# A change to a kernel

A Trainium2 kernel in Tile for eight cores. Each change is traced through the code before it is run; then its result is given, and at the end why.

## The inputs

From the reference program:

~~~python
kernel_name = 'mk_seq_postln_d1_jaxref_r4_756a73'
~~~

The reference program's inputs, by name, type and shape, before any split over the cores:

~~~text
L0_attn_batch: bfloat16 [16, 1024, 256]
L0_attn_W_qkv: bfloat16 [256, 768]
L0_attn_u_qkv: bfloat16 [768]
L0_attn_sigma_qkv: bfloat16 [1]
L0_attn_W_proj: bfloat16 [256, 256]
L0_attn_u_proj: bfloat16 [256]
L0_attn_sigma_proj: bfloat16 [1]
L0_ffn_weight_fp8: bfloat16 [256, 256]
L0_ffn_bias: bfloat16 [256]
L0_ffn_input_scale: bfloat16 [1]
L0_ffn_weight_scale: bfloat16 [1]
~~~

## The kernel

This version passes the check below.

~~~python
import numpy as np
import concourse.bass as bass
from concourse.kernels.custom_comms.mesh import tile_mesh_allgather_device
from concourse import mybir
from concourse.libnrt import PhysicalAddress, get_dma_mask_from_physical, logical_to_physical_core_id
F32 = mybir.dt.float32
BF16 = mybir.dt.bfloat16
I32 = mybir.dt.int32
ALU = mybir.AluOpType
ACTF = mybir.ActivationFunctionType
P = 128
D = 256
HEADS = 16
SEQ = 1024
NB = 2
NT = SEQ // P
EPS = 1e-5
CHUNKS = [(0, 0, 4), (1, 0, 4), (0, 4, 4), (1, 4, 2), (1, 6, 1), (1, 7, 1)]
CAPS = (1, 2, 2)
PEW = "pe"
PELAT = 1.2
DVE_AHEAD = 0.9
def input_shard_spec():
    return {"L0_attn_batch": (("core_a", "core_b", "hbm"), None, None)}
def super_units(heads, qt0, nqt):
    units = []
    m = 2 if nqt == 4 else 4
    for i in range(0, len(heads), m):
        some = heads[i:i + m]
        full = [(h, kt, qt0 + j) for h in some for kt in range(qt0) for j in range(nqt)]
        rows = [[(h, qt0 + j, qt0 + q) for q in range(j, nqt)] for j in range(nqt) for h in some]
        if nqt == 4:
            rows = rows[0:2] + [rows[2] + rows[6], rows[3] + rows[7], rows[4] + rows[5]]
        stream = [blk for row in rows for blk in row] + full
        assert len(stream) % 4 == 0
        for c in range(0, len(stream), 4):
            segs = []
            for h, kt, qt in stream[c:c + 4]:
                if segs and segs[-1][0] == h and segs[-1][1] == kt and segs[-1][2] + segs[-1][3] == qt:
                    segs[-1][3] += 1
                else:
                    segs.append([h, kt, qt, 1])
            units.append(segs)
    return units
def kernel(tc, ins, outs):
    nc = tc.nc
    x = ins["L0_attn_batch"]
    out = outs[0]
    par_np = np.zeros((P, 8), np.float32)
    for p in range(P):
        par_np[p, p // 16] = 1.0
    par_d = nc.inline_tensor(par_np, name="par_c")
    import contextlib
    with contextlib.ExitStack() as st:
        cpool = st.enter_context(tc.tile_pool(name="const", bufs=1))
        work = st.enter_context(tc.tile_pool(name="work", bufs=2))
        ppool = st.enter_context(tc.tile_pool(name="pp", bufs=9))
        spsum = st.enter_context(tc.tile_pool(name="spsum", bufs=1, space=bass.MemoryType.PSUM))
        mpsum = st.enter_context(tc.tile_pool(name="mpsum", bufs=3, space=bass.MemoryType.PSUM))
        xs = cpool.tile([P, NB * NT, D], BF16, name="xs")
        ident = cpool.tile([P, P], BF16, name="ident")
        par = cpool.tile([P, 8], F32, name="par")
        wqkv = cpool.tile([P, 2, 3 * D], BF16, name="wqkv")
        uq = cpool.tile([1, 3 * D], BF16, name="uq")
        wp = cpool.tile([P, 2, D], BF16, name="wp")
        up = cpool.tile([P, D], BF16, name="up")
        wf = cpool.tile([P, 2, D], BF16, name="wf")
        bias = cpool.tile([P, D], BF16, name="bias")
        scal = cpool.tile([P, 4], BF16, name="scal")
        xsrc = x.rearrange("b (t p) d -> p (b t) d", p=P)
        wsrc = ins["L0_attn_W_qkv"].rearrange("(c p) d -> p c d", p=P)
        nc.scalar.dma_start(out=uq[:], in_=ins["L0_attn_u_qkv"][:].unsqueeze(0))
        nc.sync.dma_start(out=wqkv[:, 0, :], in_=wsrc[:, 0, :])
        nc.scalar.dma_start(out=wqkv[:, 1, :], in_=wsrc[:, 1, :])
        nc.sync.dma_start(out=xs[:, 0:4, :], in_=xsrc[:, 0:4, :])
        nc.sync.dma_start(out=par[:], in_=par_d[:, :])
        nc.sync.dma_start(out=scal[:, 0:1], in_=ins["L0_attn_sigma_qkv"][:].partition_broadcast(P))
        nc.gpsimd.memset(ident[:], 1.0)
        nc.gpsimd.affine_select(out=ident[:], in_=ident[:], pattern=[[1, P]], compare_op=ALU.is_equal, fill=0.0,
                                base=0, channel_multiplier=-1)
        warm = cpool.tile([P, 1], F32, name="warm")
        nc.vector.memset(warm[:], 0.0)
        nc.scalar.activation(warm[:], warm[:], ACTF.Exp)
        ones = cpool.tile([P, P], F32, name="ones")
        nc.vector.memset(ones[:], 1.0)
        nc.sync.dma_start(out=xs[:, 8:12, :], in_=xsrc[:, 8:12, :])
        nc.sync.dma_start(out=wp[:], in_=ins["L0_attn_W_proj"].rearrange("(c p) d -> p c d", p=P))
        nc.sync.dma_start(out=up[:], in_=ins["L0_attn_u_proj"][:].partition_broadcast(P))
        nc.sync.dma_start(out=scal[:, 1:2], in_=ins["L0_attn_sigma_proj"][:].partition_broadcast(P))
        nc.sync.dma_start(out=scal[:, 2:3], in_=ins["L0_ffn_input_scale"][:].partition_broadcast(P))
        nc.sync.dma_start(out=scal[:, 3:4], in_=ins["L0_ffn_weight_scale"][:].partition_broadcast(P))
        nc.sync.dma_start(out=wf[:], in_=ins["L0_ffn_weight_fp8"].rearrange("(c p) d -> p c d", p=P))
        nc.sync.dma_start(out=bias[:], in_=ins["L0_ffn_bias"][:].partition_broadcast(P))
        nc.sync.dma_start(out=xs[:, 4:8, :], in_=xsrc[:, 4:8, :])
        nc.sync.dma_start(out=xs[:, 12:16, :], in_=xsrc[:, 12:16, :])
        kT = cpool.tile([P, 8, 2, NB * SEQ], BF16, name="kT")
        flags = cpool.tile([P, 8, 1], F32, name="flags")
        recs = cpool.tile([P, NB * NT * HEADS], F32, name="recs")
        rec_pos = [0]
        zero = cpool.tile([P, 512], BF16, name="zero")
        nc.gpsimd.memset(zero[:], 0.0)
        kTz = kT[:].rearrange("p a g t -> p (a g) t")
        def clear_k(blk):
            kz = kT[:, :, 1, 0:512] if blk == 0 else kTz[:, :, blk * 512:(blk + 1) * 512]
            nc.sync.dma_start(out=kz, in_=zero[:].unsqueeze(1).to_broadcast([P, 8 if blk == 0 else 16, 512]))
        ones_b = cpool.tile([1, P], BF16, name="ones_b")
        nc.vector.memset(ones_b[:], 1.0)
        half = cpool.tile([P, 4], F32, name="half")
        nc.gpsimd.memset(half[:], 0.5)
        mhalf = cpool.tile([P, 4], F32, name="mhalf")
        nc.gpsimd.memset(mhalf[:], -0.5)
        xT = cpool.tile([P, 2, NB * SEQ], BF16, name="xT")
        qT = cpool.tile([P, 2, NB * SEQ], BF16, name="qT")
        v17 = cpool.tile([P, NB * NT, HEADS, 17], BF16, name="v17")
        nc.gpsimd.memset(v17[:, :, :, 16:17], 1.0)
        osb = cpool.tile([P, NB * NT, D], BF16, name="osb")
        every = [nc.dram_tensor(f"every{ci}", [P, 7, c[2], D], BF16) for ci, c in enumerate(CHUNKS)]
        def sigma(w, u, ncols, nm, pool, tag, act):
            wu = cpool.tile([P, 2], F32, name=f"wu_{nm}")
            for c in range(2):
                junk = work.tile([P, 3 * D], BF16, tag="junk", name="junk")
                nc.vector.scalar_tensor_tensor(
                    out=junk[:, :ncols], in0=w[:, c, :], scalar=1.0, in1=u,
                    op0=ALU.mult, op1=ALU.mult, accum_out=wu[:, c:c + 1])
            wub = cpool.tile([P, 2], BF16, name=f"wub_{nm}")
            nc.vector.tensor_copy(wub[:], wu[:])
            yield 0.2, 1.2, True
            nch = ncols // P
            ps = pool.tile([P, 512], F32, tag=tag, name="sig_ps")
            for j in range(nch):
                for c in range(2):
                    nc.tensor.matmul(ps[:, j:j + 1], lhsT=w[:, c, j * P:(j + 1) * P], rhs=wub[:, c:c + 1],
                                     start=(c == 0), stop=(c == 1))
            yield PEW
            sq = cpool.tile([P, 2], F32, name=f"sq_{nm}")
            rsb = cpool.tile([P, 8], F32, name=f"rsb_{nm}")
            nc.vector.scalar_tensor_tensor(
                out=rsb[:, 6:8], in0=wub[:], scalar=1.0, in1=wub[:],
                op0=ALU.mult, op1=ALU.mult, accum_out=sq[:, 1:2])
            if act:
                nc.scalar.activation(rsb[:, :nch], ps[:, :nch], ACTF.Square, accum_out=sq[:, 0:1])
            else:
                nc.vector.tensor_copy(rsb[:, :nch], ps[:, :nch])
                nc.vector.scalar_tensor_tensor(
                    out=rsb[:, :nch], in0=rsb[:, :nch], scalar=1.0, in1=rsb[:, :nch],
                    op0=ALU.mult, op1=ALU.mult, accum_out=sq[:, 0:1])
            yield 0.2, 0.5, True
            tot = pool.tile([P, 512], F32, tag=tag, name="sig_tot")
            nc.tensor.matmul(tot[:, 0:2], lhsT=ones[:], rhs=sq[:], start=True, stop=True)
            yield PEW
            r = cpool.tile([P, 1], F32, name=f"r_{nm}")
            nc.vector.reciprocal(r[:], tot[:, 0:1])
            if act:
                nc.vector.scalar_tensor_tensor(out=qsc[:], in0=tot[:, 1:2], scalar=sig2[:], in1=r[:], op0=ALU.mult, op1=ALU.mult)
            ratio = cpool.tile([P, 1], F32, name=f"ratio_{nm}")
            nc.vector.tensor_tensor(ratio[:], tot[:, 1:2], r[:], op=ALU.mult)
            rat[nm] = ratio
            yield 0.2, 0.4
        rat = {}
        def k_mm(blk, g, pool, tag):
            tok = slice(blk * 512, (blk + 1) * 512)
            kp = pool.tile([P, 512], F32, tag=tag, name="k_ps")
            for h in range(2):
                nc.tensor.matmul(kp[:], lhsT=wqkv[:, h, D + g * P:D + (g + 1) * P], rhs=xT[:, h, tok],
                                 start=(h == 0), stop=(h == 1))
            kf = work.tile([P, 512], BF16, tag="kf", name="kf", bufs=3)
            return kp, kf
        def k_mask(blk, g, kf, which):
            tok = slice(blk * 512, (blk + 1) * 512)
            for a in which:
                nc.vector.tensor_scalar(kT[:, a, g, tok], kf[:], par[:, a:a + 1], None, op0=ALU.mult)
        def q_mm(blk, g, pool, tag):
            tok = slice(blk * 512, (blk + 1) * 512)
            qp = pool.tile([P, 512], F32, tag=tag, name="q_ps")
            for h in range(2):
                nc.tensor.matmul(qp[:], lhsT=wqkv[:, h, g * P:(g + 1) * P], rhs=xT[:, h, tok],
                                 start=(h == 0), stop=(h == 1))
            return qp
        def q_ev(blk, g, qp):
            tok = slice(blk * 512, (blk + 1) * 512)
            nc.vector.tensor_scalar(qT[:, g, tok], qp[:], qsc[:], None, op0=ALU.mult)
        def v_part(blk, tt, pool, tag, act):
            t0 = blk * 4
            vp = pool.tile([P, 2, D], F32, tag=tag, name="v_ps")
            for t in range(2):
                a = (t0 + tt * 2 + t) * P
                for h in range(2):
                    nc.tensor.matmul(vp[:, t, :], lhsT=xT[:, h, a:a + P], rhs=wqkv[:, h, 2 * D:3 * D],
                                     start=(h == 0), stop=(h == 1))
            yield PEW
            o, i = (v17[:, t0 + tt * 2:t0 + tt * 2 + 2, :, 0:16], vp[:].rearrange("p t (h e) -> p t h e", h=HEADS))
            if act:
                nc.scalar.activation(o, i, ACTF.Copy)
            else:
                nc.vector.tensor_copy(o, i)
            yield 0.2, 0.7, True
        def kq_gen(blk, g):
            kp, kf = k_mm(blk, g, mpsum, "m")
            yield PEW
            nc.vector.tensor_copy(kf[:], kp[:])
            tok = slice(blk * 512, (blk + 1) * 512)
            for a in range(8):
                nc.sync.dma_start(out=kT[16 * a:16 * a + 16, a, g, tok], in_=kf[16 * a:16 * a + 16, :])
            yield 0.2, 0.66, True
            qp = q_mm(blk, g, mpsum, "m")
            yield PEW
            q_ev(blk, g, qp)
            yield 0.2, 0.66, True
        def qkv_gen(blk):
            t0 = blk * 4
            tok = slice(blk * 512, (blk + 1) * 512)
            tp = mpsum.tile([P, 2, 512], BF16, tag="m", name="xt_ps")
            for h in range(2):
                for t in range(4):
                    nc.tensor.transpose(tp[:, h, t * P:(t + 1) * P], xs[:, t0 + t, h * P:(h + 1) * P], ident[:])
            yield PEW
            for h in range(2):
                nc.vector.tensor_copy(xT[:, h, tok], tp[:, h, :])
            yield 0.2, 1.2, True
            for g in range(2):
                yield from kq_gen(blk, g)
            if blk == 2:
                clear_k(1)
                clear_k(3)
            for tt in range(2):
                yield from v_part(blk, tt, mpsum, "m", False)
        M_ALL = {mybir.EngineType.PE, mybir.EngineType.Activation, mybir.EngineType.DVE, mybir.EngineType.SP}
        order = st.enter_context(tc.manual_schedule(engines=M_ALL))
        clear_k(0)
        clear_k(2)
        ub = spsum.tile([P, 2, 512], F32, tag="s2", name="ub")
        ub = ub[:].rearrange("p c w -> p (c w)")[:, 0:3 * D]
        for c in range(0, 3 * D, 512):
            w = min(512, 3 * D - c)
            nc.tensor.matmul(ub[:, c:c + w], lhsT=ones_b[:], rhs=uq[:, c:c + w], start=True, stop=True)
        xt_a = spsum.tile([P, 2, 512], F32, tag="s1", name="xt_a")
        xt_b = spsum.tile([P, 1, 512], F32, tag="s0", name="xt_b")
        sg = sigma(wqkv, ub, 3 * D, "qkv", mpsum, "m", True)
        next(sg)
        for h, tpp in enumerate((xt_a, xt_b)):
            tv = tpp[:, 0, :].bitcast(BF16)
            for t in range(4):
                nc.tensor.transpose(tv[:, t * P:(t + 1) * P], xs[:, t, h * P:(h + 1) * P], ident[:])
            if h == 0:
                nc.vector.tensor_copy(xT[:, h, 0:512], tv[:, 0:512])
            else:
                nc.scalar.activation(xT[:, h, 0:512], tv[:, 0:512], ACTF.Copy)
        kp0, kf0 = k_mm(0, 0, mpsum, "m")
        nc.scalar.activation(kf0[:], kp0[:], ACTF.Copy)
        next(sg)
        next(sg)
        qp0 = xt_a[:, 1, :]
        for h in range(2):
            nc.tensor.matmul(qp0, lhsT=wqkv[:, h, 0:P], rhs=xT[:, h, 0:512], start=(h == 0), stop=(h == 1))
        k_mask(0, 0, kf0, (0, 1))
        sig2 = cpool.tile([P, 1], F32, name="sig2")
        qsc = cpool.tile([P, 1], F32, name="qsc")
        nc.gpsimd.tensor_tensor(sig2[:], scal[:, 0:1], scal[:, 0:1], op=ALU.mult)
        nc.gpsimd.tensor_scalar(sig2[:], sig2[:], 0.25, None, op0=ALU.mult)
        next(sg)
        next(sg)
        nc.vector.tensor_scalar(qT[:, 0, 0:512], qp0, qsc[:], None, op0=ALU.mult)
        k_mask(0, 0, kf0, (2, 3, 4, 5, 6, 7))
        for _ in v_part(0, 0, mpsum, "m", False):
            pass
        def rest0():
            yield from kq_gen(0, 1)
        s12 = cpool.tile([P, 1], F32, name="s12")
        sc_f = cpool.tile([P, 4], F32, name="sc_f")
        inv_is = cpool.tile([P, 1], F32, name="inv_is")
        eps2 = cpool.tile([P, 1], F32, name="eps2")
        is2 = cpool.tile([P, 1], F32, name="is2")
        eis2 = cpool.tile([P, 1], F32, name="eis2")
        tail = [False]
        bias_z = cpool.tile([P, D], F32, name="bias_z")
        wfT = cpool.tile([P, 2, D], BF16, name="wfT")
        fsc = sc_f[:, 3:4]
        def prep():
            yield from sigma(wp, up[:], D, "proj", mpsum, "m", False)
            nc.vector.tensor_copy(sc_f[:], scal[:])
            r12 = cpool.tile([P, 1], F32, name="r12")
            root = cpool.tile([P, 1], F32, name="root12")
            nc.vector.tensor_tensor(r12[:], rat["qkv"][:], rat["proj"][:], op=ALU.mult)
            nc.gpsimd.tensor_tensor(root[:], r12[:], half[:, 0:1], op=ALU.pow)
            yield 1.8, 0.3
            nc.vector.scalar_tensor_tensor(out=s12[:], in0=root[:], scalar=sc_f[:, 0:1], in1=sc_f[:, 1:2], op0=ALU.mult, op1=ALU.mult)
            ais = cpool.tile([P, 1], F32, name="ais")
            nc.vector.scalar_tensor_tensor(out=ais[:], in0=sc_f[:, 2:3], scalar=-1.0, in1=sc_f[:, 2:3], op0=ALU.mult, op1=ALU.max)
            nc.vector.reciprocal(inv_is[:], ais[:])
            nc.vector.tensor_tensor(is2[:], ais[:], ais[:], op=ALU.mult)
            nc.vector.tensor_scalar(eis2[:], is2[:], EPS, None, op0=ALU.mult)
            nc.vector.scalar_tensor_tensor(out=eps2[:], in0=inv_is[:], scalar=EPS, in1=inv_is[:], op0=ALU.mult, op1=ALU.mult)
            nc.vector.tensor_scalar(bias_z[:], bias[:], inv_is[:], None, op0=ALU.mult)
            yield 0.2, 1.0, True
            wft_ps = mpsum.tile([P, 2, D], BF16, tag="m", name="wft_ps")
            for i in range(2):
                for o in range(2):
                    nc.tensor.transpose(wft_ps[:, i, o * P:(o + 1) * P], wf[:, o, i * P:(i + 1) * P], ident[:])
            yield PEW
            nc.vector.tensor_copy(wfT[:], wft_ps[:])
            yield 0.2, 0.4
        class Chunk:
            pass
        def make_chunk(ci, b, qt0, nqt):
            ch = Chunk()
            ch.ci, ch.b, ch.qt0, ch.nqt = ci, b, qt0, nqt
            ch.attn = work.tile([P, 4, D], BF16, tag="attn", name="attn")
            hgs = [(0, 0), (0, 1), (1, 0), (1, 1)]
            per = {1: 4, 2: 2, 3: 2, 4: 1}[nqt]
            ch.supers = [hgs[i:i + per] for i in range(0, 4, per)]
            ch.units = []
            ch.avt = {}
            ch.left = {}
            for si, sup in enumerate(ch.supers):
                heads = [(g, a) for (g, sh) in sup for a in range(4 * sh, 4 * sh + 4)]
                us = super_units(heads, qt0, nqt)
                ch.units += [(si, u) for u in us]
                ch.left[si] = len(us)
            return ch
        class Ent:
            pass
        class Grp:
            pass
        def emit_qk(G):
            ch = G.ch
            G.s_ps = spsum.tile([P, G.cap, 512], F32, tag="s%d" % G.slot, name="s_ps")
            for i, (si, segs) in enumerate(G.us):
                c0 = 0
                for ((g, a), kt, qlo, nq) in segs:
                    ktok = ch.b * SEQ + kt * P
                    qtok = ch.b * SEQ + qlo * P
                    nc.tensor.matmul(G.s_ps[:, i, c0:c0 + nq * P], lhsT=kT[:, a, g, ktok:ktok + P],
                                     rhs=qT[:, g, qtok:qtok + nq * P], start=True, stop=True)
                    c0 += nq * P
        def emit_exp(G):
            n = len(G.us)
            p_sb = ppool.tile([P, 2, 512], BF16, tag="p", name="p_sb")
            G.p_sb = p_sb
            nc.scalar.activation(p_sb[:, 0:n, :], G.s_ps[:, 0:n, :], ACTF.Exp)
            pos = []
            for i, (si, segs) in enumerate(G.us):
                c0 = 4 * i
                for (h, kt, qlo, nq) in segs:
                    if kt == qlo:
                        pos.append(c0)
                    c0 += nq
            pv = p_sb[:].rearrange("p c (j w) -> p (c j) w", w=P)
            while pos:
                n = 1
                if len(pos) > 1:
                    d = pos[1] - pos[0]
                    while n < len(pos) and pos[n] - pos[n - 1] == d:
                        n += 1
                v = pv[:, pos[0]:pos[n - 1] + 1:d, :] if n > 1 else pv[:, pos[0]:pos[0] + 1, :]
                nc.gpsimd.affine_select(out=v, in_=v, pattern=[[0, n], [1, P]],
                                        compare_op=ALU.is_ge, fill=0.0, base=0, channel_multiplier=-1)
                pos = pos[n:]
        def emit_av(G):
            ch = G.ch
            nqt, qt0, b = ch.nqt, ch.qt0, ch.b
            attn_v = ch.attn[:].rearrange("p t (g s x e) -> p t g s x e", g=2, s=2, x=4)
            done = 0.0
            for i, (si, segs) in enumerate(G.us):
                first = si not in ch.avt
                if first:
                    ch.avt[si] = mpsum.tile([P, nqt, len(ch.supers[si]), 4, 17], F32, tag="m", name="av_ps")
                av = ch.avt[si]
                ch.left[si] -= 1
                c0 = 0
                for bi, ((g, a), kt, qlo, nq) in enumerate(segs):
                    gi = ch.supers[si].index((g, a // 4))
                    for j in range(nq):
                        last = ch.left[si] == 0 and bi == len(segs) - 1 and j == nq - 1
                        nc.tensor.matmul(
                            av[:, qlo + j - qt0, gi, a % 4, :], lhsT=G.p_sb[:, i, c0:c0 + P],
                            rhs=v17[:, b * NT + kt, 8 * g + a, :],
                            start=first, stop=last, skip_group_check=True)
                        first = False
                        c0 += P
                if ch.left[si] == 0:
                    ng = len(ch.supers[si])
                    n0 = rec_pos[0]
                    rec_pos[0] += nqt * ng * 4
                    rec = recs[:, n0:n0 + nqt * ng * 4]
                    rv = rec.rearrange("p (t g r) -> p t g r", t=nqt, g=ng)
                    if ng == 4:
                        nc.vector.reciprocal(rv[:, 0], av[:, 0, :, :, 16])
                        nc.vector.tensor_tensor(
                            ch.attn[:, 0, :].rearrange("p (x e) -> p x e", e=16),
                            av[:, 0, :, :, 0:16].rearrange("p g x e -> p (g x) e"),
                            rec.unsqueeze(2).to_broadcast([P, 16, 16]), op=ALU.mult)
                        return 0.6
                    for gj, (gg, ss) in enumerate(ch.supers[si]):
                        nc.vector.reciprocal(rv[:, :, gj, :], av[:, :, gj, :, 16])
                        nc.vector.tensor_tensor(
                            attn_v[:, 0:nqt, gg, ss, :, :], av[:, :, gj, :, 0:16],
                            rv[:, :, gj, :].unsqueeze(3).to_broadcast([P, nqt, 4, 16]), op=ALU.mult)
                        done += 0.2 + 0.09 * nqt
            return done
        def post(ci, b, qt0, nqt, attn, exch=True):
            t0 = b * NT + qt0
            aT_ps = mpsum.tile([P, 2, 512], BF16, tag="m", name="aT_ps")
            for h in range(2):
                for t in range(nqt):
                    nc.tensor.transpose(aT_ps[:, h, t * P:(t + 1) * P], attn[:, t, h * P:(h + 1) * P], ident[:])
            aT = work.tile([P, 2, 256], BF16, tag="aT", name="aT", bufs=4)
            yield PEW
            nc.vector.tensor_copy(aT[:, :, :nqt * P], aT_ps[:, :, :nqt * P])
            yield 0.2, 0.07 + 0.13 * nqt, True
            y = work.tile([P, 2, D], F32, tag="y", name="y", bufs=4)
            mv = work.tile([P, 4, 2], F32, tag="mv", name="mv", bufs=4)
            rstd = work.tile([P, 4], F32, tag="rstd", name="rstd", bufs=4)
            x1 = work.tile([P, 2, D], F32, tag="x1", name="x1", bufs=4)
            x1b = work.tile([P, 2, D], F32, tag="x1b", name="x1b", bufs=4)
            def norm_stats(src, extra):
                bss = []
                for t in range(nqt):
                    bs = work.tile([P, 6], F32, tag="bs", name="bs", bufs=8)
                    nc.vector.bn_stats(out=bs[:], in_=src[:, t, :])
                    bss.append(bs)
                    yield 0, 0.335
                for t in range(nqt):
                    nc.vector.bn_aggr(out=mv[:, t, :], in_=bss[t][:])
                if tail[0]:
                    if extra:
                        nc.scalar.activation(rstd[:, :nqt], mv[:, :nqt, 1], ACTF.Sqrt, bias=eis2[:], scale=is2[:])
                    else:
                        nc.scalar.activation(rstd[:, :nqt], mv[:, :nqt, 1], ACTF.Sqrt, bias=eps2[:])
                    yield 0.6, 0.1
                    nc.vector.reciprocal(rstd[:, :nqt], rstd[:, :nqt])
                    return
                if extra:
                    nc.vector.tensor_scalar(rstd[:, :nqt], mv[:, :nqt, 1], EPS, is2[:], op0=ALU.add, op1=ALU.mult)
                else:
                    nc.vector.tensor_scalar(rstd[:, :nqt], mv[:, :nqt, 1], eps2[:], None, op0=ALU.add)
                nc.gpsimd.tensor_tensor(rstd[:, :nqt], rstd[:, :nqt], mhalf[:, :nqt], op=ALU.pow)
                yield 1.8, 0.45
            for tt in range(0, nqt, 2):
                n = min(2, nqt - tt)
                pj = mpsum.tile([P, 2, D], F32, tag="m", name="pj")
                for t in range(n):
                    for h in range(2):
                        nc.tensor.matmul(pj[:, t, :], lhsT=aT[:, h, (tt + t) * P:(tt + t + 1) * P], rhs=wp[:, h, :],
                                         start=(h == 0), stop=(h == 1))
                yield PEW
                nc.vector.scalar_tensor_tensor(
                    out=y[:, tt:tt + n, :], in0=pj[:, :n, :], scalar=s12[:], in1=xs[:, t0 + tt:t0 + tt + n, :],
                    op0=ALU.mult, op1=ALU.add)
                yield 0, 0.13 + 0.27 * n
            yield from norm_stats(y, True)
            xq = work.tile([P, 2, D], BF16, tag="xq", name="xq", bufs=4)
            pairs = [slice(t, min(t + 2, nqt)) for t in range(0, nqt, 2)]
            mags = [work.tile([P, 2, D], F32, tag="mag", name="mag", bufs=3) for _ in pairs]
            rqs = [work.tile([P, 2, D], F32, tag="rq", name="rq", bufs=3) for _ in pairs]
            for t in range(nqt):
                nc.vector.tensor_scalar(x1[:, t, :], y[:, t, :], mv[:, t, 0:1], rstd[:, t:t + 1],
                                        op0=ALU.subtract, op1=ALU.mult)
                if t % 2 == 1 or t == nqt - 1:
                    yield 0, 0.33 * nqt
            for ts, mag in zip(pairs, mags):
                nn = ts.stop - ts.start
                nc.vector.tensor_scalar(mag[:, :nn, :].bitcast(I32), x1[:, ts, :].bitcast(I32), 0x7F800000, 0x00400000,
                                        op0=ALU.bitwise_and, op1=ALU.bitwise_or)
            yield 0, 0.07 + 0.13 * nqt
            for ts, mag in zip(pairs, mags):
                nn = ts.stop - ts.start
                nc.vector.tensor_scalar(mag[:, :nn, :], mag[:, :nn, :], float(2 ** 20), 1.5 * 2 ** 14,
                                        op0=ALU.mult, op1=ALU.max)
            yield 0, 0.07 + 0.13 * nqt
            for ts, mag, rq in zip(pairs, mags, rqs):
                nn = ts.stop - ts.start
                nc.vector.tensor_tensor(rq[:, :nn, :], x1[:, ts, :], mag[:, :nn, :], op=ALU.add)
                yield 0, 0.07 + 0.27 * nn
            for i, (ts, mag, rq) in enumerate(zip(pairs, mags, rqs)):
                nn = ts.stop - ts.start
                nc.vector.tensor_tensor(xq[:, ts, :], rq[:, :nn, :], mag[:, :nn, :], op=ALU.subtract)
                yield 0, 0.07 + 0.27 * nn
            for t in range(nqt):
                nc.vector.tensor_tensor(x1b[:, t, :], x1[:, t, :], bias_z[:], op=ALU.add)
                yield 0.1, 0.33, t == nqt - 1
            qT_ps = mpsum.tile([P, 2, 512], BF16, tag="m", name="qT_ps")
            for h in range(2):
                for t in range(nqt):
                    nc.tensor.transpose(qT_ps[:, h, t * P:(t + 1) * P], xq[:, t, h * P:(h + 1) * P], ident[:])
            xqT = work.tile([P, 2, 256], BF16, tag="xqT", name="xqT", bufs=4)
            yield PEW
            nc.vector.tensor_scalar(xqT[:, :, :nqt * P], qT_ps[:, :, :nqt * P], 448.0, -448.0, op0=ALU.min, op1=ALU.max)
            yield 0.2, 0.07 + 0.13 * nqt, True
            for tt in range(0, nqt, 2):
                n = min(2, nqt - tt)
                fp = mpsum.tile([P, 2, D], F32, tag="m", name="fp")
                for t in range(n):
                    for h in range(2):
                        nc.tensor.matmul(fp[:, t, :], lhsT=xqT[:, h, (tt + t) * P:(tt + t + 1) * P], rhs=wfT[:, h, :],
                                         start=(h == 0), stop=(h == 1))
                yield PEW
                nc.vector.scalar_tensor_tensor(
                    out=y[:, tt:tt + n, :], in0=fp[:, :n, :], scalar=fsc, in1=x1b[:, tt:tt + n, :],
                    op0=ALU.mult, op1=ALU.add)
                yield 0, 0.13 + 0.27 * n
            yield from norm_stats(y, False)
            for t in range(nqt):
                nc.vector.tensor_scalar(osb[:, t0 + t, :], y[:, t, :], mv[:, t, 0:1], rstd[:, t:t + 1],
                                        op0=ALU.subtract, op1=ALU.mult)
            if exch:
                exchange(*((ci,) + CHUNKS[ci]))
        outv = out.rearrange("(r b) (t p) d -> r b p t d", r=8, p=P)
        with tc.collective(replica_groups=[list(range(8))], shared_outs=[e[:] for e in every] + [flags[:]], sems=len(CHUNKS) + 1) as cc:
            def exchange(ci, b, qt0, nqt):
                t0 = b * NT + qt0
                sl = slice(t0, t0 + nqt)
                for arm in tc.SwitchCoreId([mybir.EngineType.Pool, mybir.EngineType.SP], n=128):
                    rank = arm.logical % 8
                    base = arm.logical - rank
                    root = PhysicalAddress.from_phys(logical_to_physical_core_id(base, arm.node_id_4), node_id=arm.node_id_4)
                    if rank:
                        cc.remote_dma(every[ci][:, rank - 1, :, :], osb[:, sl, :], remote_sem=cc.sems[ci], pid=root.pnc,
                                      routing_id=root.rid, dma_engine_mask=get_dma_mask_from_physical(arm.pa.phys, root.phys))
                    else:
                        cc.wait_entry_barrier(synchronizes=[every[ci][:]])
                        total = sum(bin(get_dma_mask_from_physical(
                            logical_to_physical_core_id(base + r, arm.node_id_4), root.phys)).count("1") for r in range(1, 8))
                        cc.wait_inc(cc.sems[ci], total, acquire=[every[ci][:]])
                        nc.sync.dma_start(out=outv[0, b, :, qt0:qt0 + nqt, :], in_=osb[:, sl, :])
                        for t in range(nqt):
                            nc.sync.dma_start(out=outv[1:8, b, :, qt0 + t, :],
                                              in_=every[ci][:, :, t, :].rearrange("p r d -> r p d"))
            chunks = {}
            fill = []
            names = {}
            now = [0.0]
            def add(name, gen, pe=True):
                ent = Ent()
                ent.gen, ent.name, ent.ready, ent.pe, ent.wait = gen, name, now[0], pe, False
                fill.append(ent)
                names[name] = ent
            dve = [0.0]
            def step(ent):
                try:
                    y_ = next(ent.gen)
                except StopIteration:
                    fill.remove(ent)
                    names.pop(ent.name, None)
                    dve[0] = max(dve[0], now[0]) + 0.4
                    return
                if y_ is PEW:
                    ent.wait, ent.pe, ent.ready = True, False, now[0] + PELAT
                else:
                    ent.wait = False
                    dve[0] = max(dve[0], now[0]) + y_[1]
                    ent.ready = dve[0] + y_[0]
                    ent.pe = len(y_) > 2 and y_[2]
            def run_fill():
                pe_done = False
                while True:
                    waiting = any(e.wait for e in fill)
                    for ent in sorted(fill, key=lambda e: not e.wait):
                        if "prep" in names and ent.name.startswith("post"):
                            continue
                        if ent.pe:
                            if not waiting and not pe_done and ent.ready <= now[0] + 0.4:
                                pe_done = True
                                step(ent)
                                break
                        elif ent.ready <= max(now[0], dve[0]) and dve[0] < now[0] + DVE_AHEAD:
                            step(ent)
                            break
                    else:
                        return
            def drain(name):
                while name in names:
                    step(names[name])
            seq = []
            for ci, (b, qt0, nqt) in enumerate(CHUNKS):
                chunks[ci] = ch = make_chunk(ci, b, qt0, nqt)
                for u in ch.units:
                    if seq and seq[-1].ch is ch and len(seq[-1].us) < seq[-1].cap:
                        seq[-1].us.append(u)
                    else:
                        G = Grp()
                        G.ch, G.us, G.slot = ch, [u], len(seq) % len(CAPS)
                        G.cap = CAPS[G.slot]
                        seq.append(G)
            need = {1: "qkv2", 2: "qkv1", 3: "qkv3"}
            def qk(i):
                if i >= len(seq):
                    return
                G = seq[i]
                if G is not seq[0] and G.ch is not seq[i - 1].ch and G.ch.ci in need:
                    drain(need[G.ch.ci])
                if G.ch.ci == 0 and any(u[0] > 1 for u in G.us):
                    drain("rest0")
                emit_qk(G)
            add("rest0", rest0())
            add("qkv2", qkv_gen(2))
            add("prep", prep(), False)
            add("qkv1", qkv_gen(1))
            add("qkv3", qkv_gen(3))
            AHEAD, LAG = 3, 3
            nbad = cpool.tile([P, 2], F32, name="nbad")
            mine = cpool.tile([P, 1], F32, name="mine")
            nrec = NB * NT * HEADS
            nlast = CHUNKS[-1][2] * HEADS
            def guard_early():
                for i, lo, hi in ((0, 0, nrec - nlast),):
                    lim = work.tile([P, 256], F32, tag="lim", name="lim")
                    nc.vector.tensor_scalar(lim[:, lo:hi], recs[:, lo:hi], 1e-20, 1e20, op0=ALU.max, op1=ALU.min)
                    yield 0, 0.1
                    nc.vector.scalar_tensor_tensor(out=lim[:, lo:hi], in0=lim[:, lo:hi], scalar=1.0, in1=recs[:, lo:hi],
                                                   op0=ALU.mult, op1=ALU.not_equal, accum_out=nbad[:, i:i + 1])
                    yield 0, 0.1
            def av_step(j):
                ev = emit_av(seq[j])
                if ev:
                    dve[0] = max(dve[0], now[0] + 0.9) + ev
                pch = seq[j].ch
                if j + 1 < len(seq) and seq[j + 1].ch is not pch:
                    for o in range(0, pch.nqt, 2):
                        gen = post(pch.ci, pch.b, pch.qt0 + o, min(2, pch.nqt - o), pch.attn[:, o:, :], o + 2 >= pch.nqt)
                        add(f"post{pch.ci}_{o}", gen)
                        fill.insert(sum(e.name.startswith("post") for e in fill[:-1]), fill.pop())
                    if seq[j + 1].ch is seq[-1].ch:
                        add("guard0", guard_early(), False)
            for i in range(AHEAD):
                qk(i)
            for i, G in enumerate(seq):
                now[0] += 0.426 * len(G.us) + 0.05
                emit_exp(G)
                qk(i + AHEAD)
                if i == 0:
                    for _ in v_part(0, 1, mpsum, "m", False):
                        pass
                if i >= LAG:
                    av_step(i - LAG)
                if i < len(seq) - 3:
                    run_fill()
            for j in range(len(seq) - LAG, len(seq)):
                av_step(j)
            tail[0] = True
            def guard():
                for i, lo, hi in ((1, nrec - nlast, nrec),):
                    lim = work.tile([P, 256], F32, tag="lim", name="lim")
                    nc.vector.tensor_scalar(lim[:, lo:hi], recs[:, lo:hi], 1e-20, 1e20, op0=ALU.max, op1=ALU.min)
                    yield 0, 0.1
                    nc.vector.scalar_tensor_tensor(out=lim[:, lo:hi], in0=lim[:, lo:hi], scalar=1.0, in1=recs[:, lo:hi],
                                                   op0=ALU.mult, op1=ALU.not_equal, accum_out=nbad[:, i:i + 1])
                    yield 0, 0.1
                fps = mpsum.tile([P, 512], F32, tag="m", name="flag_ps")
                for i in range(2):
                    nc.tensor.matmul(fps[:, 0:1], lhsT=ones[:], rhs=nbad[:, i:i + 1], start=(i == 0), stop=(i == 1))
                yield 0, 0.1
                nc.vector.tensor_copy(mine[:], fps[:, 0:1])
                cc.remote_dma_broadcast_einops(flags[:], mine[:], remote_sem=cc.sems[len(CHUNKS)], repeat="R p f -> S p R f")
                cc.wait_inc(cc.sems[len(CHUNKS)], 16, acquire=[flags[:]])
                yield 0, 0.1
            nc.scalar.activation(warm[:], ones[:, 0:1], ACTF.Sqrt)
            ch = seq[-1].ch
            add("guard", guard())
            add("last", post(ch.ci, ch.b, ch.qt0, ch.nqt, ch.attn))
            while fill:
                for ent in list(reversed(fill)):
                    step(ent)
            assert rec_pos[0] == NB * NT * HEADS
            fsum = cpool.tile([P, 1], F32, name="fsum")
            flag = cpool.tile([P, 1], I32, name="flag")
            nc.vector.tensor_reduce(fsum[:], flags[:, :, 0], axis=mybir.AxisListType.X, op=ALU.add)
            nc.vector.tensor_scalar(flag[:], fsum[:], 0.0, 1.0, op0=ALU.add, op1=ALU.min)
        def careful():
            tail[0] = False
            neg = cpool.tile([P, P], F32, name="neg")
            nc.vector.memset(neg[:], 0.0)
            nc.gpsimd.affine_select(out=neg[:], in_=neg[:], pattern=[[-1, P]], compare_op=ALU.is_ge, fill=-3.0e38,
                                    base=0, channel_multiplier=1)
            for b in range(NB):
                for qt0 in (0, 4):
                    attn = work.tile([P, 4, D], BF16, tag="attn", name="attn")
                    for j in range(4):
                        qt = qt0 + j
                        n = (qt + 1) * P
                        q0 = b * SEQ + qt * P
                        for h in range(HEADS):
                            g, a = h // 8, h % 8
                            sp = spsum.tile([P, 2, 512], F32, tag="s1", name="sp")
                            sf = sp[:].rearrange("p c w -> p (c w)")
                            for c in range(0, n, 512):
                                w = min(512, n - c)
                                nc.tensor.matmul(sf[:, c:c + w], lhsT=qT[:, g, q0:q0 + P],
                                                 rhs=kT[:, a, g, b * SEQ + c:b * SEQ + c + w], start=True, stop=True)
                            nc.vector.tensor_tensor(sf[:, n - P:n], sf[:, n - P:n], neg[:], op=ALU.add)
                            mx = work.tile([P, 1], F32, tag="mx", name="mx")
                            nc.vector.tensor_reduce(mx[:], sf[:, 0:n], axis=mybir.AxisListType.X, op=ALU.max)
                            nc.vector.tensor_scalar(mx[:], mx[:], -1.0, None, op0=ALU.mult)
                            pr = ppool.tile([P, 2, 512], BF16, tag="p", name="pr")
                            pf = pr[:].rearrange("p c w -> p (c w)")
                            nc.scalar.activation(pf[:, 0:n], sf[:, 0:n], ACTF.Exp, bias=mx[:])
                            pt = spsum.tile([P, 8, P], BF16, tag="s0", name="pt")
                            for k in range(qt + 1):
                                nc.tensor.transpose(pt[:, k, :], pf[:, k * P:(k + 1) * P], ident[:])
                            pts = ppool.tile([P, 8, P], BF16, tag="p", name="pts")
                            nc.vector.tensor_copy(pts[:, 0:qt + 1, :], pt[:, 0:qt + 1, :])
                            ov = mpsum.tile([P, 512], F32, tag="m", name="ov")
                            for k in range(qt + 1):
                                nc.tensor.matmul(ov[:, 0:17], lhsT=pts[:, k, :], rhs=v17[:, b * NT + k, h, :],
                                                 start=(k == 0), stop=(k == qt))
                            rc = work.tile([P, 1], F32, tag="rc", name="rc")
                            nc.vector.reciprocal(rc[:], ov[:, 16:17])
                            nc.vector.tensor_scalar(attn[:, j, h * 16:(h + 1) * 16], ov[:, 0:16], rc[:], None, op0=ALU.mult)
                    for o in (0, 2):
                        for _ in post(0, b, qt0 + o, 2, attn[:, o:, :], exch=False):
                            pass
        bad = nc.values_load(flag[0:1, 0:1], min_val=0, max_val=1)
        with tc.If(bad > 0):
            careful()
            all_o = nc.dram_tensor("all_o", [8, P, NB * NT, D], BF16)
            my_o = nc.dram_tensor("my_o", [P, NB * NT, D], BF16)
            nc.sync.dma_start(out=my_o[:, :, :], in_=osb[:])
            tile_mesh_allgather_device(tc, all_o[:, :, :, :], my_o[:, :, :], replica_groups=[list(range(8))])
            for r in range(8):
                for b in range(NB):
                    nc.sync.dma_start(out=outv[r, b], in_=all_o[r, :, b * NT:(b + 1) * NT, :])
~~~

## The check

Each version is built for the chip and then run in the instruction-level simulator with its race detector on. The run must end, and the outputs must be finite and agree with the reference within bounds. A version can fail by a data race, a semaphore race, a deadlock, NaN or inf, wrong values, a read of memory that it has not written, or a refusal by the build. The simulator fills memory that was never written with NaN and refuses most reads of bytes that still belong to an earlier tile. Tile gives a tile its slot at its first write; tiles of one tag take their slots in the order in which the code first writes them, while other ready work may be reordered; a deadlock over slots is found when the kernel is built.

## Change 1, to the kernel above

~~~diff
--- before.py
+++ after.py
@@ -304,7 +304,7 @@
         def make_chunk(ci, b, qt0, nqt):
             ch = Chunk()
             ch.ci, ch.b, ch.qt0, ch.nqt = ci, b, qt0, nqt
-            ch.attn = work.tile([P, 4, D], BF16, tag="attn", name="attn")
+            ch.attn = work.tile([P, 4, D], BF16, tag="attn", name="attn", bufs=4)
             hgs = [(0, 0), (0, 1), (1, 0), (1, 1)]
             per = {1: 4, 2: 2, 3: 2, 4: 1}[nqt]
             ch.supers = [hgs[i:i + per] for i in range(0, 4, per)]
@@ -358,8 +358,7 @@
         def emit_av(G):
             ch = G.ch
             nqt, qt0, b = ch.nqt, ch.qt0, ch.b
-            attn_v = ch.attn[:].rearrange("p t (g s x e) -> p t g s x e", g=2, s=2, x=4)
-            done = 0.0
+            evs = []
             for i, (si, segs) in enumerate(G.us):
                 first = si not in ch.avt
                 if first:
@@ -378,25 +377,29 @@
                         first = False
                         c0 += P
                 if ch.left[si] == 0:
-                    ng = len(ch.supers[si])
-                    n0 = rec_pos[0]
-                    rec_pos[0] += nqt * ng * 4
-                    rec = recs[:, n0:n0 + nqt * ng * 4]
-                    rv = rec.rearrange("p (t g r) -> p t g r", t=nqt, g=ng)
-                    if ng == 4:
-                        nc.vector.reciprocal(rv[:, 0], av[:, 0, :, :, 16])
-                        nc.vector.tensor_tensor(
-                            ch.attn[:, 0, :].rearrange("p (x e) -> p x e", e=16),
-                            av[:, 0, :, :, 0:16].rearrange("p g x e -> p (g x) e"),
-                            rec.unsqueeze(2).to_broadcast([P, 16, 16]), op=ALU.mult)
-                        return 0.6
-                    for gj, (gg, ss) in enumerate(ch.supers[si]):
-                        nc.vector.reciprocal(rv[:, :, gj, :], av[:, :, gj, :, 16])
-                        nc.vector.tensor_tensor(
-                            attn_v[:, 0:nqt, gg, ss, :, :], av[:, :, gj, :, 0:16],
-                            rv[:, :, gj, :].unsqueeze(3).to_broadcast([P, nqt, 4, 16]), op=ALU.mult)
-                        done += 0.2 + 0.09 * nqt
-            return done
+                    evs.append((ch, si, av))
+            return evs
+        def evacuate(ch, si, av):
+            nqt = ch.nqt
+            attn_v = ch.attn[:].rearrange("p t (g s x e) -> p t g s x e", g=2, s=2, x=4)
+            ng = len(ch.supers[si])
+            n0 = rec_pos[0]
+            rec_pos[0] += nqt * ng * 4
+            rec = recs[:, n0:n0 + nqt * ng * 4]
+            rv = rec.rearrange("p (t g r) -> p t g r", t=nqt, g=ng)
+            if ng == 4:
+                nc.vector.reciprocal(rv[:, 0], av[:, 0, :, :, 16])
+                nc.vector.tensor_tensor(
+                    ch.attn[:, 0, :].rearrange("p (x e) -> p x e", e=16),
+                    av[:, 0, :, :, 0:16].rearrange("p g x e -> p (g x) e"),
+                    rec.unsqueeze(2).to_broadcast([P, 16, 16]), op=ALU.mult)
+                return 0.65
+            for gj, (gg, ss) in enumerate(ch.supers[si]):
+                nc.vector.reciprocal(rv[:, :, gj, :], av[:, :, gj, :, 16])
+                nc.vector.tensor_tensor(
+                    attn_v[:, 0:nqt, gg, ss, :, :], av[:, :, gj, :, 0:16],
+                    rv[:, :, gj, :].unsqueeze(3).to_broadcast([P, nqt, 4, 16]), op=ALU.mult)
+            return (0.3 + 0.09 * nqt) * ng
         def post(ci, b, qt0, nqt, attn, exch=True):
             t0 = b * NT + qt0
             aT_ps = mpsum.tile([P, 2, 512], BF16, tag="m", name="aT_ps")
@@ -535,6 +538,8 @@
                 fill.append(ent)
                 names[name] = ent
             dve = [0.0]
+            evict = [0.0]
+            pes = [0.0]
             def step(ent):
                 try:
                     y_ = next(ent.gen)
@@ -546,20 +551,21 @@
                 if y_ is PEW:
                     ent.wait, ent.pe, ent.ready = True, False, now[0] + PELAT
                 else:
+                    dve[0] = max(dve[0], now[0]) + y_[1]
+                    if ent.wait:
+                        evict[0] = dve[0]
                     ent.wait = False
-                    dve[0] = max(dve[0], now[0]) + y_[1]
                     ent.ready = dve[0] + y_[0]
                     ent.pe = len(y_) > 2 and y_[2]
             def run_fill():
-                pe_done = False
                 while True:
-                    waiting = any(e.wait for e in fill)
+                    busy = any(e.wait for e in fill) + len(evacs) + (evict[0] > now[0] + 0.3)
                     for ent in sorted(fill, key=lambda e: not e.wait):
                         if "prep" in names and ent.name.startswith("post"):
                             continue
                         if ent.pe:
-                            if not waiting and not pe_done and ent.ready <= now[0] + 0.4:
-                                pe_done = True
+                            if busy == 0 and pes[0] >= 1 and ent.ready <= now[0] + 0.4:
+                                pes[0] = 0
                                 step(ent)
                                 break
                         elif ent.ready <= max(now[0], dve[0]) and dve[0] < now[0] + DVE_AHEAD:
@@ -609,18 +615,25 @@
                     nc.vector.scalar_tensor_tensor(out=lim[:, lo:hi], in0=lim[:, lo:hi], scalar=1.0, in1=recs[:, lo:hi],
                                                    op0=ALU.mult, op1=ALU.not_equal, accum_out=nbad[:, i:i + 1])
                     yield 0, 0.1
+            evacs = []
             def av_step(j):
-                ev = emit_av(seq[j])
-                if ev:
-                    dve[0] = max(dve[0], now[0] + 0.9) + ev
+                for ev in emit_av(seq[j]):
+                    evacs.append([now[0] + 0.9, ev, None])
                 pch = seq[j].ch
                 if j + 1 < len(seq) and seq[j + 1].ch is not pch:
-                    for o in range(0, pch.nqt, 2):
-                        gen = post(pch.ci, pch.b, pch.qt0 + o, min(2, pch.nqt - o), pch.attn[:, o:, :], o + 2 >= pch.nqt)
-                        add(f"post{pch.ci}_{o}", gen)
-                        fill.insert(sum(e.name.startswith("post") for e in fill[:-1]), fill.pop())
-                    if seq[j + 1].ch is seq[-1].ch:
-                        add("guard0", guard_early(), False)
+                    evacs[-1][2] = (pch, seq[j + 1].ch is seq[-1].ch)
+            def flush(all_=False):
+                while evacs and (all_ or evacs[0][0] <= now[0]):
+                    _, ev, done = evacs.pop(0)
+                    dve[0] = max(dve[0], now[0]) + evacuate(*ev)
+                    if done:
+                        pch, near_end = done
+                        for o in range(0, pch.nqt, 2):
+                            gen = post(pch.ci, pch.b, pch.qt0 + o, min(2, pch.nqt - o), pch.attn[:, o:, :], o + 2 >= pch.nqt)
+                            add(f"post{pch.ci}_{o}", gen)
+                            fill[-1].ready = dve[0] + 0.2
+                        if near_end:
+                            add("guard0", guard_early(), False)
             for i in range(AHEAD):
                 qk(i)
             for i, G in enumerate(seq):
@@ -630,12 +643,15 @@
                 if i == 0:
                     for _ in v_part(0, 1, mpsum, "m", False):
                         pass
+                flush()
                 if i >= LAG:
                     av_step(i - LAG)
                 if i < len(seq) - 3:
+                    pes[0] += len(G.us) / 2.5
                     run_fill()
             for j in range(len(seq) - LAG, len(seq)):
                 av_step(j)
+            flush(True)
             tail[0] = True
             def guard():
                 for i, lo, hi in ((1, nrec - nlast, nrec),):
@@ -673,7 +689,7 @@
                                     base=0, channel_multiplier=1)
             for b in range(NB):
                 for qt0 in (0, 4):
-                    attn = work.tile([P, 4, D], BF16, tag="attn", name="attn")
+                    attn = work.tile([P, 4, D], BF16, tag="attn", name="attn", bufs=4)
                     for j in range(4):
                         qt = qt0 + j
                         n = (qt + 1) * P
~~~

### Trace

1. Hunks in order.
- `make_chunk`: tag "attn" goes from the pool's 2 slots to `bufs=4`.
- `emit_av`: only matmuls remain; it returns `(ch, si, av)` for finished supers.
- `evacuate`: the reciprocal and multiply into `recs` and `ch.attn`, moved here.
- `evict`, `pes`, `step`: Python-side timing estimates.
- `run_fill`: PE steps gated by `busy == 0 and pes[0] >= 1`.
- `av_step`/`flush`: evacuation is queued in `evacs` and emitted later; posts are added at the end of `fill`.
- Main loop: `flush()` after `qk`, `flush(True)` before the tail.
- `careful`: the same `bufs=4`.

2. Names and operands. `evacs` is assigned before `run_fill` is first called, and `evict` and `pes` before `step`. `evacuate` rebuilds `attn_v`, `rec` and `rv` from its arguments. The instructions are the former ones: DVE with one PSUM input (`av`) and SBUF outputs. `step` sets `evict[0]` before clearing `ent.wait`.

3. SBUF, in bytes per partition. Large constants: `kT` 65536; `xs`, `xT`, `qT`, `osb` 8192 each; `v17` 8704; `wqkv` 3072; the others about 10240. With about 33 small tiles at 32 bytes the constants come to about 121400. Work: `y`, `x1`, `x1b`, `attn` 8192 each; `mag`, `rq` 6144 each; `aT`, `xq`, `xqT` 4096 each; `junk` and `kf` 3072 each; `lim` 2048; small tiles 640: 66176. "pp": 18432. The total is near 206000 against about 212800 (the Trainium skill's SBUF page gives about 208 KiB usable), so roughly 7 KiB stay free. PSUM keeps 5 + 3 banks.

4. Units and groups. Chunk 0 (`nqt=4`, `qt0=0`): 20 blocks per two heads, 5 units; 10 units per super, 40 in all. `CAPS = (1, 2, 2)` packs 5 units into 3 groups, so each super fills 6 groups and the chunk 24 (0..23). Chunk 1 takes 24..47 alike. Chunk 2 has 104 units, 26 per super, groups 48..110. Chunk 3 has two supers of 22, chunk 4 one of 28, chunk 5 one of 32.

5. Does delayed evacuation overfill tag "m" (3 slots)? A super's tile A waits in `evacs` until `now` has grown by 0.9: one iteration if the next group has two units (0.902), two if the next has one (0.476). The shortest super spans 6 groups, so two finished tiles never wait together. The next super's tile B may be written meanwhile: A and B make two.

6. The third holder is a generator tile W between `PEW` and its evacuation. `busy` counts `e.wait` and `len(evacs)`, so `run_fill` starts no second W, and none at all while A waits. Every step that writes a new "m" tile must be gated by `ent.pe`: `xt_ps`, `k_ps`, `q_ps`, `v_ps`, `sig_ps`, `sig_tot`, `wft_ps`, `aT_ps`, `pj`, `qT_ps` and `fp` all follow a yield ending in True or start an entry with `pe=True`. The loop `for tt in range(0, nqt, 2)` runs once per post, as each post gets at most 2 tiles. A + B + W is exactly three.

7. `drain` ignores the gate. Could A, B, W and a drained tile D meet, with DVE reading D before A in its queue? That would be a cycle, since D needs A's slot.
- `drain("rest0")`: first unit with `si` 2 is unit 20, group 12, so `qk(12)` at i = 9. `av_step(5)` at i = 8 ended super 0. A waits; B (group 6) is written only after `qk`, at i = 9. Live: A, W, D.
- `drain("qkv2")`: `qk(24)` at i = 21. Super 2 ended in group 17, `av_step` at i = 20. A waits, B (group 18) comes after `qk`. Live: A, W, D.
- `drain("qkv1")`: `qk(48)` at i = 45, the same alignment (groups 41 and 42). Three again.
- `drain("qkv3")`: `qk(111)` at i = 108; `av_step` has reached local group 56, while super 2 ended at local 46, long flushed. Live: B, W, D.
Each drained tile is read before the next is written, so D occupies one slot. The limit is met, never exceeded.

8. After the drain at i = 21, group 21 has one unit, so A is not yet flushed when `av_step(18)` writes B. Every D is already evacuated in code, leaving A, B, W. At i = 22 `flush` emits A's evacuation; it depends on PE work that precedes it.

9. Chunk hand-off. `evacs[-1][2] = (pch, ...)` follows the append of the chunk's last super, since its last group brings `left` to 0. Posts are added after `evacuate`, so their transposes read a completely written `attn`. `guard0` is added after chunk 4's evacuation, so `recs[0:240]` has been written; chunk 5's last 16 are written by `flush(True)` ahead of `guard`. FIFO popping keeps `rec_pos` in order.

10. Four "attn" slots for six chunks: chunk 4's first write needs `post0` to have transposed chunk 0's tile. Posts now queue behind `qkv1` and `qkv3`. The `pes` gate grants about one PE step per 2 to 3 groups. Between i = 45 and 111 that is roughly 25 steps: at most 8 for `qkv3`, then about 16 for four posts. Chunk 4's evacuation comes near i = 155, so `post0` and probably `post1` are past their first transposes. `prep` ranks ahead of `qkv1` and needs only three PE steps.

11. Could `post{ci}_2` overtake `post{ci}_0` and call `exchange` before the other half of `osb` is written? `_0` stands earlier in `fill` and enters each stage first, so its `ready` is never later; `run_fill` picks it first. In the reversed tail loop `_2` would need to be level with `_0`; chunk 2's pair starts near i = 115 with about 58 groups left, some 23 PE steps for 8 needed, so both should have finished. This is an estimate.

12. Post tiles: `y` and its companions have 4 slots, `mag` and `rq` 3. From `mag` to `xq` every yield is `0, ...`, so the earliest post continues before a later one enters. Four steps at about 1.8 µs each against a post latency of 15 to 20 µs gives two or three posts in flight.

13. Tail. `post4` probably remains, alongside `last`, `guard` and perhaps `guard0`. Each "m" tile written in one round is read in the next, in the same order, so a blocked PE write waits only on DVE work that needs earlier tiles. `guard0` needs two rounds and `guard`'s matmul on `nbad` comes in round three, so `nbad[:, 0:1]` is written first. `fps` is read in the following step.

14. Weighing. No new access lacks a writer and no operand is illegal. The riskiest change is holding `av` in the three-slot tag across `drain`; it closes because `qk(i + AHEAD)` precedes `av_step(i - LAG)` in the iteration, so B is absent there while A waits, and because `busy` counts `e.wait`. The remaining doubt is the estimated pace of the posts. The forecast is a pass, with a slot deadlock the likeliest alternative.

Verdict before the run: it passes the check (chance of passing: 79 in 100).

### Result

The version passed the check.

## Why change 1 passed

A near version deadlocked:

~~~text
concourse.bass_interp.DeadlockException: Deadlock detected!
Tile attn_247 (needed by I-1416, InstTensorTensor from kernel.py::399) is waiting for a slot of tag 'attn' (without tag= or offset=, a tile's tag is its name) of pool 'work' (bufs=2); all of that tag's slots are held by attn_245, attn_246.
If the tiles on a line above must be live at the same time, raise bufs= for their tag or give some of them another tag.
Core 0, ins I-1483, InstTensorCopy from kernel.py::411 deadlocked waiting for instruction I-1416, InstTensorTensor from kernel.py::399 to start in instruction I-1483
[cut]
~~~

From that version to this one:

~~~diff
--- before.py
+++ after.py
@@ -305,5 +305,5 @@
             ch = Chunk()
             ch.ci, ch.b, ch.qt0, ch.nqt = ci, b, qt0, nqt
-            ch.attn = work.tile([P, 4, D], BF16, tag="attn", name="attn")
+            ch.attn = work.tile([P, 4, D], BF16, tag="attn", name="attn", bufs=4)
             hgs = [(0, 0), (0, 1), (1, 0), (1, 1)]
             per = {1: 4, 2: 2, 3: 2, 4: 1}[nqt]
@@ -690,5 +690,5 @@
             for b in range(NB):
                 for qt0 in (0, 4):
-                    attn = work.tile([P, 4, D], BF16, tag="attn", name="attn")
+                    attn = work.tile([P, 4, D], BF16, tag="attn", name="attn", bufs=4)
                     for j in range(4):
                         qt = qt0 + j
~~~

The easiest place to break was the "attn" tag. The rule comes from the message: a tile needing a slot waits while all of its tag's slots are held.

In the starting kernel two slots sufficed. There `fill.insert(sum(e.name.startswith("post") for e in fill[:-1]), fill.pop())` put each post ahead of the remaining qkv generators, so its transposes, the readers of `attn`, came early in PE order. This version drops that line. Posts stand behind `qkv1` and `qkv3`, and `busy == 0 and pes[0] >= 1` paces their PE steps.

The near version kept two slots. I-1416, a TensorTensor at line 399, is the attention multiply in the `for gj` loop of `evacuate` and waited for attn_247 while attn_245 and attn_246 were held. These are likely chunks 2, 0 and 1. I-1483, at line 411, is the `aT` copy of a post and waited for I-1416 to start. The rest of the cycle is cut.

With `bufs=4` the third and fourth tiles take free slots. Only chunk 4's tile must wait for chunk 0's readers. Chunk 4 spans groups 138 to 154, so its first write follows `av_step(154)` at i = 157. Chunk 2's first super ends in group 63, is stepped at i = 66 and evacuated one trip later, at i = 67, because group 67 has two units. `post0` thus gains roughly 90 trips, and chunk 5 likewise needs only chunk 1's tile free. Both `tile` calls of the tag, in `make_chunk` and `careful`, now say 4.

On a chip. No chip run of this version is shown, and a pass in the simulator leaves that open.

The trace in hindsight. The forecast was right. Step 10 decided it: it asked which post must have read its tile before the fifth "attn" write. Its "near i = 155" is an estimate; the recount puts `av_step(154)` at i = 157, which only widens the margin. Step 14 ranks `av` across `drain` as the riskiest change, but the near run broke on "attn"; step 10 had closed that only by an estimated pace, with "probably" for `post1`. The space sum, group ranges and drain trips recount correctly. Steps 10, 11 and 12 rest on estimated pace. The pass settles, for this schedule, that the "m", "attn", `y` and `mag` slots suffice and, in the simulator, that no half-written `osb` slice caused a reported fault. Step 13's tail order is settled likewise.

To carry over. When a change moves a tile's readers later in the issue order, such as posts queued behind other generators, count how many tiles of that tag are first written before the oldest one's last reader is issued, and compare that with `bufs`.
